# A change to a kernel

A Trainium2 kernel in raw Bass. Each change is traced through the code before it is run; then its result is given, and at the end why.

## The inputs

The reference program's inputs, by name, type and shape:

~~~text
L0_attn_x: float32 [16, 512, 256]
L0_attn_Wq: float32 [256, 256]
L0_attn_Wkv_short: float32 [256, 512]
L0_attn_Wkv_long: float32 [256, 512]
L0_attn_Wo: float32 [256, 256]
L0_attn_mix_weight: float32 []
L0_attn_decay_factor: float32 []
L0_ffn_wf: float32 [256, 256]
L0_ffn_uf: float32 [256, 256]
L0_ffn_bf: float32 [256]
L0_ffn_wi: float32 [256, 256]
L0_ffn_ui: float32 [256, 256]
L0_ffn_bi: float32 [256]
L0_ffn_wc: float32 [256, 256]
L0_ffn_uc: float32 [256, 256]
L0_ffn_bc: float32 [256]
L0_ffn_wo: float32 [256, 256]
L0_ffn_uo: float32 [256, 256]
L0_ffn_bo: float32 [256]
L0_ffn_in_c: float32 [256]
~~~

## The kernel

This version passes the check below. Parts that the changes do not touch are left out, as marked.

~~~python
import concourse.bass as bass
from concourse import mybir
from concourse.alu_op_type import AluOpType as ALU
from contextlib import ExitStack
F32 = mybir.dt.float32
F32R = mybir.dt.float32r
BF16 = mybir.dt.bfloat16
ACT = mybir.ActivationFunctionType
B, L, H = 16, 512, 256
P = 128
NH = 16
HD = H // NH
TC = L // P
KC = H // P
GH = 4
GATES = 3
UNITS = 2 * NH // GH
SLOTS = UNITS * TC
RING = 4
AHEAD = 8
SCALE = 0.25
LEAD = 3
BACK = 4
EPS = 1e-5
BIAS_ROW = 3 * HD
NB = 2 * (TC - 1) + 1
MAX_ROW = BIAS_ROW + NB
ROWS = MAX_ROW + 2
HALF = P // 2
TINY = 2.0 ** -20
VW = HD + 1
VHALF = 8 * VW + HD - 1
TASKS = {0: ("v", 2, 0), 3: ("v", 3, 0), 4: ("ot", 0, -1), 7: ("ot", 1, -1), 8: ("xt", 0, 1), 11: ("xt", 1, 1),
         12: ("kq", 0, 1), 15: ("kq", 1, 1), 16: ("kq", 2, 1), 19: ("wo", 0, -1), 20: ("wo", 1, -1),
         23: ("v", 0, 1), 24: ("v", 1, 1), 27: ("kq", 3, 1), 28: ("kq", 4, 1), 31: ("kq", 5, 1),
         2: ("pvt", UNITS - 1, -1)}
TASKS |= {4 * u + 6: ("pvt", u, 0) for u in range(UNITS - 1)}
TASKS |= {4 * u - 3: ("shift", u, 0) for u in range(1, UNITS)} | {SLOTS - 3: ("shift", 0, 1)}
NORM_SLOT = 25
COUNT = {"v": 4, "ot": 2, "wo": 2, "xt": 2, "kq": 6, "pvt": UNITS, "shift": UNITS}
def exists(b):
    return not isinstance(b, int) or 0 <= b < B
def wait(eng, sem, b, per, k):
    value = b * per + k
    if isinstance(value, int) and value <= 0:
        return
    eng.wait_ge(sem, value)
def bodies(body):
    for b in range(-1, B + 1):
        body(b)
def unit_of(b, u):
    return (b, u) if u < UNITS else (b + 1, u - UNITS)
def attention_phase(nc, shared, x, x1, Wq, Wks, Wkl, Wo, mix, decay, wx, uc, gate_bias, wo, uo, bo, in_c, ident, tri, eye, qrows, krows, kab):
    ctx = ExitStack()
    with ctx:
        sb = lambda n, s, d=F32: ctx.enter_context(nc.sbuf_tensor(n, s, d))
        pb = lambda n, s: ctx.enter_context(nc.psum_tensor(n, s, F32))
        sem = lambda n: ctx.enter_context(nc.semaphore(n))
        w_hi, w_lo = sb("w_hi", [P, 4, KC, H], F32R), sb("w_lo", [P, 4, KC, H], F32R)
        wv_hi, wv_lo = sb("wv_hi", [P, KC, 2, 2, P], F32R), sb("wv_lo", [P, KC, 2, 2, P], F32R)
        x_in, probs, id_sb, x1_stored = shared.x_step, shared.probs, shared.ident, shared.x1_stored
        x_res = sb("x_res", [P, TC, H])
        xt_h, xt_l = sb("xt_h", [P, KC, L], F32R), sb("xt_l", [P, KC, L], F32R)
        kq_h, kq_l = sb("kq_h", [P, 3, 2, L], F32R), sb("kq_l", [P, 3, 2, L], F32R)
        k_op = [sb(f"k_op{i}", [P, GH // 2, L], F32R) for i in range(RING)]
        q_op = [sb(f"q_op{i}", [P, GH // 2, L], F32R) for i in range(RING)]
        vals = sb("vals", [P, TC, 2, 2, VHALF])
        maxes = sb("maxes", [P, 2, 2, GH // 2, TC])
        shift_rows = sb("shift_rows", [GH * TC, 2, P], F32R)
        pv_sb = sb("pv_sb", [P, 2, L])
        rden = sb("rden", [P, 2, TC, GH])
        o_att = [sb(f"o_att{a}", [P, TC, NH, HD]) for a in range(2)]
        o_sum = sb("o_sum", [P, TC, H])
        ot_h, ot_l = sb("ot_h", [P, KC, L], F32R), sb("ot_l", [P, KC, L], F32R)
        res = sb("res", [P, TC, H])
        stats, mv = sb("stats", [P, TC, 6]), sb("mv", [P, TC, 2])
        veps, rstd, nmr = (sb(n, [P, TC]) for n in ("veps", "rstd", "nmr"))
        consts = sb("consts", [P, 3, TC])
        tri_sb, tri_b = sb("tri_sb", [P, 2, 2, P]), sb("tri_b", [P, 2, 2, P], BF16)
        eye_sb, eye_b = sb("eye_sb", [P, HALF]), sb("eye_b", [P, HALF], BF16)
        small = sb("small", [P, 16])
        MIX, DECAY, EXPM, DENOM, LONG, SHORT, C, ABS, FAR, NEAR, LAM, INV, SIGN, R = (small[:, i:i + 1] for i in range(14))
        TMP = small[:, 14:15]
        kab_sb = sb("kab_sb", [ROWS - BIAS_ROW, 4])
        NR = ROWS - BIAS_ROW
        stage = probs[:, :, :, :].rearrange("p a h n -> p (a h n)")
        st_q = stage[:, 0:512].rearrange("p (k n) -> p k n", k=KC)
        st_kv = [stage[:, 512 + 1024 * a:1536 + 1024 * a].rearrange("p (k n) -> p k n", k=KC) for a in range(2)]
        st_o = stage[:, 2560:3072].rearrange("p (k n) -> p k n", k=KC)
        rows_in = o_sum[:, :, :].rearrange("p t n -> p (t n)")
        rows_tmp = res[:, :, :].rearrange("p t n -> p (t n)")
        rows_out = ot_h[:, :, :].rearrange("p k n -> p (k n)")
        rows_h = ot_l[:, :, :].rearrange("p k n -> p (k n)")
        b_ps = [pb(f"b_ps{i}", [P, 2, L]) for i in range(2)]
        a_ps = [pb(f"a_ps{i}", [P, L]) for i in range(2)]
        pv_ps = pb("pv_ps", [P, L])
        work = pb("work", [P, L])
        const_in, rows_set, setup, ones_set, exp_mix = map(sem, ("const_in", "rows_set", "setup", "ones_set", "exp_mix"))
        x_loaded, res_loaded = map(sem, ("x_loaded", "res_loaded"))
        k_loaded = [sem(f"k_loaded{i}") for i in range(RING)]
        q_loaded = [sem(f"q_loaded{i}") for i in range(RING)]
        shift_loaded = [sem(f"shift_loaded{i}") for i in range(2)]
        full = {n: sem(f"{n}_full") for n in COUNT}
        b_full, a_full, pv_full = map(sem, ("b_full", "a_full", "pv_full"))
        a_reduced, exp_done, pv_copied = map(sem, ("a_reduced", "exp_done", "pv_copied"))
        xt_hi, kq_hi, ot_hi = map(sem, ("xt_hi", "kq_hi", "ot_hi"))
        rden_done, osum_done, bn_done, mv_done = map(sem, ("rden_done", "osum_done", "bn_done", "mv_done"))
        ln_step, normed = map(sem, ("ln_step", "normed"))
        done = {n: sem(f"{n}_done") for n in COUNT}
        w_hi_done, w_lo_done, rows_made, scales = map(sem, ("w_hi_done", "w_lo_done", "rows_made", "scales"))
        N_ROWS, N_SCALES, N_SETUP = 4, 13, 2
        weights = [(w_hi[:, 0, :, :], w_lo[:, 0, :, :], st_q, 1.0),
                   (w_hi[:, 1, :, :], w_lo[:, 1, :, :], st_kv[0][:, :, 0:H], 1.0),
                   (w_hi[:, 2, :, :], w_lo[:, 2, :, :], st_kv[1][:, :, 0:H], INV)]
        weights += [(wv_hi[:, k, :, a, :], wv_lo[:, k, :, a, :], st_kv[a][:, k, H:2 * H].rearrange("p (f n) -> p f n", f=2),
# ... lines 116 to 119 left out
        def _(sp):
# ... lines 121 to 128 left out
            for i in range(RING):
                for at in (0, HALF):
                    copy_words(q_op[i][at + BIAS_ROW:at + MAX_ROW, :, :],
                               rows_h[0:NB, 0:L].unsqueeze(1).to_broadcast([NB, GH // 2, L])).then_inc(rows_set, 16)
                    copy_words(k_op[i][at + BIAS_ROW:at + ROWS, :, :],
                               rows_out[0:NR, i % 2 * L:(i % 2 + 1) * L].unsqueeze(1).to_broadcast([NR, GH // 2, L])).then_inc(rows_set, 16)
            def load_rows(dst, h, part, half, pos, order, s):
                at = pos + HD * h
                for r, src in enumerate(order):
                    to = HALF * (h % 2) + HD * r
                    copy_words(dst[to:to + HD, h // 2, :], src[at:at + HD, part, half, :]).then_inc(s, 16)
            def projected(b, n):
                if isinstance(b, int):
                    wait(sp, done["kq"], b, 6, n)
            def load_k(b, u, h):
                if exists(b):
                    g, att = u // 2, u % 2
                    if h == 0:
                        projected(b, 3 * (g // 2) + 2 * att + 1)
                        wait(sp, b_full, b, 2 * SLOTS, 8 * (u - RING + 1))
                    load_rows(k_op[u % RING], h, 2 * att, g // 2, 64 * (g % 2), (kq_h, kq_l, kq_h), k_loaded[u % RING])
            def load_q(b, g, h):
                if exists(b):
                    if h == 0:
                        projected(b, 3 * (g // 2) + 2)
                        wait(sp, b_full, b, 2 * SLOTS, 2 * (8 * g - 14))
                    load_rows(q_op[g], h, 1, g // 2, 64 * (g % 2), (kq_h, kq_h, kq_l), q_loaded[g])
            def body(b):
                for s in range(SLOTS):
                    first = isinstance(b, int) and b == -1
                    if s % 4 == 0 and not (first and s == 20) or first and s == 18:
                        for h in range(GH):
                            load_k(*unit_of(b, (s + 3) // 4 + 3), h)
                    if s % 8 == 2:
                        bb, u = unit_of(b, (s + 14) // 4)
                        for h in range(GH):
                            load_q(bb, u // 2, h)
                    if s in TASKS and TASKS[s][0] == "shift":
                        _, u, off = TASKS[s]
                        bb = b + off
                        if exists(bb):
                            wait(sp, done["shift"], bb, UNITS, u + 1)
                            row = MAX_ROW + u % 2
                            copy_words(q_op[u // 2][row:row + HALF + 1:HALF, :, :].rearrange("r h (t n) -> r (h t) n", n=P),
                                       shift_rows[:, u % 2, :]).then_inc(shift_loaded[u % 2], 16)
            bodies(body)
            sp.wait_ge(full["xt"], 2 * B)
            sp.wait_ge(x1_stored, 16 + 16 * (B - 1))
            sp.dma_start(x_in[:, :, :], x1[0].rearrange("(c p) n -> p c n", p=P)).then_inc(shared.x_in, 16)
            sp.wait_ge(pv_full, B * SLOTS)
            for g, w in enumerate((wo, uo)):
                sp.dma_start(shared.stage_o[:, g, :, :], w.rearrange("(k p) n -> p k n", p=P)).then_inc(shared.output_in, 16)
# ... lines 181 to 188 left out
        def _(pool):
# ... lines 190 to 193 left out
            def body(b):
                bb = b - 1
                if exists(bb):
                    wait(pool, done["pvt"], bb, UNITS, UNITS)
                    pool.tensor_tensor(o_sum[:, :, :], o_att[0][:, :, :, :].rearrange("p t h d -> p t (h d)"),
                                       o_att[1][:, :, :, :].rearrange("p t h d -> p t (h d)"), ALU.add).then_inc(osum_done, 1)
                    wait(pool, mv_done, bb, TC, TC)
                    pool.tensor_tensor(veps[:, :], mv[:, :, 1], consts[:, 0, :], ALU.add).then_inc(ln_step, 1)
                    wait(pool, ln_step, bb, 4, 3 + 1)
                    pool.tensor_tensor(rstd[:, :], veps[:, :], consts[:, 1, :], ALU.pow).then_inc(ln_step, 1)
                    pool.tensor_tensor(nmr[:, :], mv[:, :, 0], consts[:, 2, :], ALU.mult).then_inc(ln_step, 1)
                    wait(pool, ln_step, bb, 4, 3 + 3)
                    pool.tensor_tensor(nmr[:, :], nmr[:, :], rstd[:, :], ALU.mult).then_inc(ln_step, 1)
            bodies(body)
        @block.scalar
        def _(act):
            act.dma_start(x_in[:, :, :], x[0].rearrange("(t p) n -> p t n", p=P)).then_inc(x_loaded, 16)
            act.wait_ge(const_in, 12 * 16)
            act.activation(EXPM, MIX, ACT.Exp, scale=-1.0).then_inc(exp_mix, 1)
            act.wait_ge(scales, N_SCALES)
            for hi, _, value, factor in weights:
                act.activation(hi, value, ACT.Copy, scale=factor).then_inc(w_hi_done, 1)
            def exp_pair(b, s, hp):
                wait(act, b_full, b, 2 * SLOTS, 2 * s + hp + 1)
                wait(act, pv_full, b, SLOTS, s - 1)
                act.activation(probs[:, s % 2, 2 * hp:2 * hp + 2, :], b_ps[hp][:, :, :], ACT.Exp,
                               scale=LAM if s // 4 % 2 else 1.0).then_inc(exp_done, 1)
            def part_or_values(b, s):
                if s not in TASKS or not exists(b + TASKS[s][2]):
                    return
                kind, n, off = TASKS[s]
                bb = b + off
                if kind in ("xt", "kq", "ot"):
                    dst, ready, scale = {"xt": (xt_h[:, n % 2, :], xt_hi, 1.0), "ot": (ot_h[:, n % 2, :], ot_hi, 1.0),
                                         "kq": (kq_h[:, n % 3, n // 3, :], kq_hi, SCALE if n % 3 == 1 else 1.0)}[kind]
                    wait(act, full[kind], bb, COUNT[kind], n + 1)
                    act.activation(dst, work[:, :], ACT.Copy, scale=scale).then_inc(ready, 1)
                if kind == "v":
                    wait(act, full["v"], bb, 4, n + 1)
                    if n == 2:
                        wait(act, pv_full, bb, SLOTS, 0)
                    for j in range(2):
                        src = work[:, 256 * j:256 * j + 256].rearrange("p (a h d) -> p a h d", a=2, d=HD)
                        dst = vals[:, 2 * (n % 2) + j, n // 2, :, 0:8 * VW].rearrange("p a (h e) -> p a h e", e=VW)[:, :, :, 0:HD]
                        act.activation(dst, src, ACT.Copy).then_inc(done["v"], 1)
            def body(b):
                for s in range(SLOTS):
                    if s == 1 and exists(b) and exists(b + 1):
                        act.dma_start(x_in[:, :, :], x[b + 1].rearrange("(t p) n -> p t n", p=P)).then_inc(x_loaded, 16)
                    if s == 21 and exists(b):
                        wait(act, done["wo"], b, 2, 0)
                        act.dma_start(x_res[:, :, :], x[b].rearrange("(t p) n -> p t n", p=P)).then_inc(res_loaded, 16)
                    if exists(b):
                        exp_pair(b, s, 0)
                    part_or_values(b, s)
                    if exists(b):
                        exp_pair(b, s, 1)
                    if 0 <= s - NORM_SLOT < TC and exists(b - 1):
                        t = s - NORM_SLOT
                        wait(act, ln_step, b - 1, 4, 3 + 4)
                        act.activation(res[:, t, :], res[:, t, :], ACT.Identity, bias=nmr[:, t:t + 1],
                                       scale=rstd[:, t:t + 1]).then_inc(normed, 1)
                        if t == TC - 1:
                            wait(act, normed, b - 1, TC, TC)
                            act.dma_start(x1[b - 1].rearrange("(t p) n -> p t n", p=P), res[:, :, :]).then_inc(x1_stored, 16)
                    if s % 4 == 0:
                        bb, u = (b, s // 4 - 1) if s else (b - 1, UNITS - 1)
                        if exists(bb):
                            wait(act, pv_full, bb, SLOTS, 4 * u + 4)
                            act.activation(pv_sb[:, u % 2, :], pv_ps[:, :], ACT.Copy).then_inc(pv_copied, 1)
            bodies(body)
        @block.vector
        def _(dve):
            made = {rows_made: 0, scales: 0}
            def step(count, *instructions):
                for i in instructions:
                    i.then_inc(count, 1)
                made[count] += len(instructions)
                dve.wait_ge(count, made[count])
# ... lines 273 to 287 left out
            def rows_of_bias():
                step(rows_made, dve.tensor_scalar(rows_out[0:NR, L:2 * L], rows_in[0:NR, L:2 * L], kab_sb[:, 2:3], None, ALU.mult),
                     dve.tensor_copy(rows_out[0:NR, 0:L], rows_in[0:NR, 0:L]),
                     dve.tensor_copy(rows_h[0:NB, 0:L], rows_tmp[0:NB, 0:L]),
                     dve.memset(TMP, 0.0))
                assert made[rows_made] == N_ROWS
# ... lines 294 to 297 left out
            def weights_rest(pieces):
                for n in pieces:
                    hi, lo, value, factor = weights[n]
                    dve.wait_ge(w_hi_done, n + 1)
                    dve.scalar_tensor_tensor(lo, value, factor, hi.bitcast(F32), ALU.mult, ALU.subtract).then_inc(w_lo_done, 1)
            weights_rest(range(3))
            def rest(dst, hi, sem_hi, kind, bb, n, scale):
                wait(dve, sem_hi, bb, COUNT[kind], n + 1)
                dve.scalar_tensor_tensor(dst, work[:, :], scale, hi.bitcast(F32), ALU.mult, ALU.subtract).then_inc(done[kind], 1)
            def body(b):
                for s in range(SLOTS):
                    if isinstance(b, int) and b == -1 and s == 12:
                        rows_of_bias()
                    if isinstance(b, int) and b == -1 and s == 13:
                        weights_rest(range(3, len(weights)))
                        dve.tensor_scalar(tri_b[:, :, :, :], tri_sb[:, :, :, :], R, None, ALU.mult).then_inc(setup, 1)
                        dve.tensor_copy(eye_b[:, :], eye_sb[:, :]).then_inc(setup, 1)
                    if s == 22 and exists(b - 1):
                        wait(dve, bn_done, b - 1, TC, TC)
                    bb, u = unit_of(b, (s + AHEAD) // 4)
                    def reduce(h, bb=bb, u=u, s=s):
                        if exists(bb):
                            wait(dve, a_full, bb, 16 * UNITS, 16 * u + 4 * (s % 4) + h + 1)
                            dve.reduce_max(maxes[:, u % 2, h % 2, h // 2, s % 4:s % 4 + 1], a_ps[h % 2][:, :],
                                           mybir.AxisListType.X).then_inc(a_reduced, 1)
                    before = 2 if s in TASKS and TASKS[s][0] == "pvt" else 3
                    for h in range(before):
                        reduce(h)
                    if s in TASKS and exists(b + TASKS[s][2]):
                        kind, n, off = TASKS[s]
                        bb = b + off
                        if kind == "xt":
                            rest(xt_l[:, n, :], xt_h[:, n, :], xt_hi, kind, bb, n, 1.0)
                        if kind == "kq":
                            rest(kq_l[:, n % 3, n // 3, :], kq_h[:, n % 3, n // 3, :], kq_hi, kind, bb, n, SCALE if n % 3 == 1 else 1.0)
                        if kind == "ot":
                            rest(ot_l[:, n, :], ot_h[:, n, :], ot_hi, kind, bb, n, 1.0)
                        if kind == "shift":
                            wait(dve, full["shift"], bb, UNITS, n + 1)
                            wait(dve, shift_loaded[n % 2], bb, 16 * UNITS // 2, 16 * (n // 2))
                            dve.tensor_scalar(shift_rows[:, n % 2, :], work[0:GH * TC, 0:P], -1.0, None, ALU.mult).then_inc(done["shift"], 1)
                        if kind == "pvt":
                            g, att = n // 2, n % 2
                            o = work[:, :].rearrange("p (t h e) -> p t h e", t=TC, h=GH)
                            wait(dve, full["pvt"], bb, UNITS, n + 1)
                            dve.reciprocal(rden[:, att, :, :], o[:, :, :, HD]).then_inc(rden_done, 1)
                            wait(dve, rden_done, bb, UNITS, n + 1)
                            if n < 2:
                                wait(dve, osum_done, bb, 1, 0)
                            dve.tensor_tensor(o_att[att][:, :, GH * g:GH * g + GH, :], o[:, :, :, 0:HD],
                                              rden[:, att, :, :].unsqueeze(3).to_broadcast([P, TC, GH, HD]),
                                              ALU.mult).then_inc(done["pvt"], 1)
                        if kind == "wo":
                            wait(dve, full["wo"], bb, 2, n + 1)
                            wait(dve, res_loaded, bb, 16, 16)
                            wait(dve, x1_stored, bb, 16, 16)
                            r = res[:, 2 * n:2 * n + 2, :]
                            dve.tensor_tensor(r, work[:, :].rearrange("p (t n) -> p t n", t=2), x_res[:, 2 * n:2 * n + 2, :],
                                              ALU.add).then_inc(done["wo"], 1)
                            wait(dve, done["wo"], bb, 2, n + 1)
                            for j in range(2):
                                dve.bn_stats(stats[:, 2 * n + j, :], res[:, 2 * n + j, :]).then_inc(bn_done, 1)
                    for h in range(before, GH):
                        reduce(h)
                    if s == 22 and exists(b - 1):
                        for t in range(TC):
                            dve.bn_aggr(mv[:, t, :], stats[:, t, :]).then_inc(mv_done, 1)
            bodies(body)
        @block.tensor
        def _(pe):
            pe.wait_ge(const_in, 12 * 16)
            def three(out, lhs, rhs):
                last = None
                pairs = [(k, a, c) for k in range(KC) for a, c in ((0, 0), (1, 0), (0, 1))]
                for i, (k, a, c) in enumerate(pairs):
                    last = pe.matmul(out, lhs(a, k), rhs(c, k), start=(i == 0), stop=(i == len(pairs) - 1))
                return last
            def diagonal(bank, which, h, chunk, last):
                at = HALF * (h % 2)
                for half in range(2):
                    yield pe.matmul(bank[:, P * chunk + HALF * half:P * chunk + HALF * half + HALF], tri_b[at:at + HALF, which, half, :],
                                    eye_b[at:at + HALF, :], start=False, stop=last and half == 1)
            def score_pair(b, s, hp):
                u, c = s // 4, s % 4
                q, k = q_op[u // 2], k_op[u % RING]
                if c == 0 and hp == 0:
                    wait(pe, shift_loaded[u % 2], b, 16 * UNITS // 2, 16 * (u // 2 + 1))
                wait(pe, exp_done, b, 2 * SLOTS, 2 * s + hp - 1)
                rows = MAX_ROW + 1 + u % 2
                for j in range(2):
                    last = pe.matmul(b_ps[hp][:, j, :], k[HALF * j:HALF * j + rows, hp, P * c:P * c + P], q[HALF * j:HALF * j + rows, hp, :],
                                     start=True, stop=u % 2 == 0)
                if u % 2:
                    for pair in zip(*(diagonal(b_ps[hp][:, j, :], 1, j, c, True) for j in range(2))):
                        last = pair[1]
                last.then_inc(b_full, 1)
            def score_for_max(b, s, h):
                bb, u = unit_of(b, (s + AHEAD) // 4)
                c = s % 4
                if not exists(bb):
                    return
                q, k = q_op[u // 2], k_op[u % RING]
                if c == 0 and h == 0:
                    wait(pe, k_loaded[u % RING], bb, 384, 192 * (u // RING + 1))
                    wait(pe, q_loaded[u // 2], bb, 192, 192)
                    if isinstance(bb, int) and bb == 0 and u == 0:
                        pe.wait_ge(rows_set, 16 * 4 * RING)
                        pe.wait_ge(setup, N_SETUP)
                        pe.wait_ge(ones_set, 1)
                wait(pe, a_reduced, bb, 16 * UNITS, 16 * u + 4 * c + h - 1)
                at = HALF * (h % 2)
                last = pe.matmul(a_ps[h % 2][:, :], q[at:at + MAX_ROW, h // 2, P * c:P * c + P], k[at:at + MAX_ROW, h // 2, :],
                                 start=True, stop=u % 2 == 0)
                if u % 2:
                    for last in diagonal(a_ps[h % 2][:, :], 0, h, c, True):
                        pass
                last.then_inc(a_full, 1)
            def weigh(b, s):
                u, c = s // 4, s % 4
                g, att = u // 2, u % 2
                wait(pe, exp_done, b, 2 * SLOTS, 2 * s + 2)
                if c == 0:
                    wait(pe, pv_copied, b, UNITS, u)
                    if u in (0, UNITS // 2):
                        wait(pe, done["v"], b, 8, 4 if u == 0 else 8)
                for h in range(GH):
                    at = VW * (GH * (g % 2) + h)
                    last = pe.matmul(pv_ps[32 * h:32 * h + 32, :], vals[:, c, g // 2, att, at:at + 32], probs[:, s % 2, h, :],
                                     start=(c == 0), stop=(c == TC - 1))
                last.then_inc(pv_full, 1)
            def work_task(b, s):
                kind, n, off = TASKS[s]
                bb = b + off
                if not exists(bb):
                    return
                for back in range(1, SLOTS + 1):
                    at, ob = (s - back, b) if s >= back else (s - back + SLOTS, b - 1)
                    if isinstance(ob, int) and ob < -1:
                        break
                    if at in TASKS and exists(ob + TASKS[at][2]):
                        k0, n0, off0 = TASKS[at]
                        per, m = (8, 2 * n0 + 2) if k0 == "v" else (COUNT[k0], n0 + 1)
                        wait(pe, done[k0], ob + off0, per, m)
                        break
                if kind == "xt":
                    wait(pe, x_loaded, bb, 16, 16)
                    for t in range(TC):
                        last = pe.transpose(work[:, P * t:P * t + P], x_in[:, t, P * n:P * n + P], id_sb[:, :])
                if kind == "kq":
                    w, half = (1, 0, 2)[n % 3], n // 3
                    if isinstance(bb, int) and bb == 0 and n == 0:
                        pe.wait_ge(w_lo_done, 3)
                    wait(pe, done["xt"], bb, 2, 2)
                    last = three(work[:, :], lambda a, k: (w_hi, w_lo)[a][:, w, k, P * half:P * half + P],
                                 lambda a, k: (xt_h, xt_l)[a][:, k, :])
                if kind == "v":
                    wait(pe, done["xt"], bb, 2, 2)
                    if isinstance(bb, int) and bb == 0 and n == 0:
                        pe.wait_ge(w_lo_done, len(weights))
                    for j in range(2):
                        t = 2 * (n % 2) + j
                        last = three(work[:, 256 * j:256 * j + 256], lambda a, k: (xt_h, xt_l)[a][:, k, P * t:P * t + P],
                                     lambda a, k: (wv_hi, wv_lo)[a][:, k, n // 2, :, :])
                if kind == "ot":
                    wait(pe, osum_done, bb, 1, 1)
                    for t in range(TC):
                        last = pe.transpose(work[:, P * t:P * t + P], o_sum[:, t, P * n:P * n + P], id_sb[:, :])
                if kind == "wo":
                    wait(pe, done["ot"], bb, 2, 2)
                    for j in range(2):
                        t = 2 * n + j
                        last = three(work[:, 256 * j:256 * j + 256], lambda a, k: (ot_h, ot_l)[a][:, k, P * t:P * t + P],
                                     lambda a, k: (w_hi, w_lo)[a][:, 3, k, :])
                if kind == "pvt":
                    wait(pe, pv_copied, bb, UNITS, n + 1)
                    for t in range(TC):
                        last = pe.transpose(work[:, P * t:P * t + P], pv_sb[:, n % 2, P * t:P * t + P], id_sb[:, :])
                if kind == "shift":
                    wait(pe, a_reduced, bb, 16 * UNITS, 16 * n + 16)
                    last = pe.transpose(work[0:GH * TC, 0:P], maxes[:, n % 2, :, :, :].rearrange("p a h t -> p (a h t)"), id_sb[:, :])
                last.then_inc(full[kind], 1)
            def body(b):
                for s in range(SLOTS):
                    if exists(b):
                        score_pair(b, s, 0)
                    score_for_max(b, s, 0)
                    score_for_max(b, s, 1)
                    if s in TASKS:
                        work_task(b, s)
                    if exists(b):
                        score_pair(b, s, 1)
                    score_for_max(b, s, 2)
                    score_for_max(b, s, 3)
                    bb, ss = (b, s - 1) if s else (b - 1, SLOTS - 1)
                    if exists(bb):
                        weigh(bb, ss)
            bodies(body)
class Shared:
    def __init__(self, nc, ctx):
        sb = lambda n, s: ctx.enter_context(nc.sbuf_tensor(n, s, F32))
        sem = lambda n: ctx.enter_context(nc.semaphore(n))
        self.ident = sb("ident_sb", [P, P])
        self.x_step = sb("x_step", [P, TC, H])
        self.bias_in, self.c_in, self.bo_row = sb("bias_in", [P, GATES, KC]), sb("c_in", [P, KC]), sb("bo_row", [P, H])
        self.probs = sb("probs", [P, 2, GH, L])
        stage = self.probs[:, :, :, :].rearrange("p a h n -> p (a h n)")
        self.stage_w = stage[:, 0:1536].rearrange("p (g k n) -> p g k n", g=GATES, k=KC)
        self.stage_u = stage[:, 1536:3072].rearrange("p (g k n) -> p g k n", g=GATES, k=KC)
        self.stage_o = stage[:, 3072:4096].rearrange("p (g k n) -> p g k n", g=2, k=KC)
        self.x1_stored, self.x_in, self.output_in, self.wx_in, self.uc_in, self.params_in = map(
            sem, ("x1_stored", "x_step_in", "output_in", "wx_in", "uc_in", "params_in"))
def recurrence_phase(nc, shared, x1, out):
    T = B
    ctx = ExitStack()
    with ctx:
        sb = lambda n, s, d=F32: ctx.enter_context(nc.sbuf_tensor(n, s, d))
        pb = lambda n, s: ctx.enter_context(nc.psum_tensor(n, s, F32))
        sem = lambda n: ctx.enter_context(nc.semaphore(n))
# ... lines 516 to 528 left out
        consts, fence = sb("consts2", [P, 3, TC]), sb("fence", [P, 1])
        gate_ps = [pb(f"gate_ps{i}", [P, L]) for i in range(GATES * KC)]
        work = [pb(f"work2_{i}", [P, L]) for i in range(2)]
        w_hi, w_lo, biased, state_set, state_hi_set, xs_full, xs_hi, xs_lo = map(sem, (
            "w2_hi_done", "w2_lo_done", "biased", "state_set", "state_hi_set", "xs_full", "xs_hi", "xs_lo"))
# ... lines 534 to 545 left out
        def rounds(eng, round_of_steps):
            round_of_steps(0, True, False)
            with eng.Fori(1, T // BACK - 1) as r:
                round_of_steps(r, False, False)
            round_of_steps(T // BACK - 1, False, True)
        @block.sync
        def _(sp):
            sp.wait_ge(shared.x1_stored, 16 + 16 * B)
            for t in range(BACK):
                sp.dma_start(x_back[:, t, :, :], tokens(x1[t])).then_inc(in_back[t], 16)
            for t in range(T):
                if t + BACK < T:
                    sp.wait_ge(sum_done, t + 1)
                    sp.dma_start(x_back[:, t % BACK, :, :], tokens(x1[t + BACK])).then_inc(in_back[t % BACK], 16)
                sp.wait_ge(normed, TC * (t + 1))
                sp.dma_start(tokens(out[t]), summed[:, t % BACK, :, :]).then_inc(stored[t % BACK], 16)
            for i in range(BACK):
                sp.wait_ge(stored[i], 16 * T // BACK)
        @block.gpsimd
        def _(pool):
# ... lines 566 to 570 left out
            def add_state(t):
                pool.tensor_tensor(hpre[:, t, 1:TC, :], hpre[:, t, 1:TC, :], c_out[:, 1:TC, :], ALU.add).then_inc(pool_added, 1)
            def scales(r, i, first):
                t = r * BACK + i
                if not first:
                    pool.wait_ge(normed, t * TC - (BACK - 1) * TC)
                pool.wait_ge(mv_done, t * TC + TC)
                pool.tensor_tensor(veps[:, i, :], mv[:, i, :, 1], consts[:, 0, :], ALU.add).then_inc(ln_step, 1)
                pool.wait_ge(ln_step, t * 4 + 3 + 1)
                pool.tensor_tensor(rstd[:, i, :], veps[:, i, :], consts[:, 1, :], ALU.pow).then_inc(ln_step, 1)
                pool.tensor_tensor(nmr[:, i, :], mv[:, i, :, 0], consts[:, 2, :], ALU.mult).then_inc(ln_step, 1)
                pool.wait_ge(ln_step, t * 4 + 3 + 3)
                pool.tensor_tensor(nmr[:, i, :], nmr[:, i, :], rstd[:, i, :], ALU.mult).then_inc(ln_step, 1)
            def round_of_steps(r, first, last):
                for i in range(BACK):
                    if i + LEAD < BACK or not last:
                        add_state(r * BACK + i + LEAD)
                    scales(r, i, first)
# ... lines 589 to 592 left out
        def _(act):
            def weight_hi(n):
                loaded, loads, hi, _, value, factor = pieces[n]
                act.wait_ge(loaded, 16 * loads)
                act.activation(hi, value, ACT.Copy, scale=factor).then_inc(w_hi, 1)
            def gate(t, n):
                k, g = n // GATES, n % GATES
                act.wait_ge(gate_full, t * 6 + n + 1)
                act.activation(act_out[:, k, g, :], gate_ps[n][:, :], ACT.Tanh, bias=bias[:, g, k:k + 1],
                               scale=0.5 if g < 2 else 1.0).then_inc(gate_done, 1)
            def state_hi(t, k):
                act.wait_ge(s_done, t * 2 + k + 1)
                act.activation(s_h[:, k, :], state[:, k, :], ACT.Copy).then_inc(s_hi, 1)
            def step_hi(t, k):
                act.wait_ge(xs_full, t * 2 + k + 1)
                act.activation(xt_h[:, k, :], work[k][:, :], ACT.Copy).then_inc(xs_hi, 1)
            def keep_hpre(t):
                act.wait_ge(hp_full, t * 2 + 1)
                act.activation(hpre[:, t, 0:2, :], work[0][:, :].rearrange("p (c n) -> p c n", c=2), ACT.Copy).then_inc(hp_done, 1)
            def load_step(t):
                act.dma_start(x_step[:, :, :], tokens(x1[t])).then_inc(x_in, 16)
# ... lines 614 to 639 left out
            with act.Fori(0, T - 3) as t:
                step(t, True, True, True)
            step(T - 3, True, True, False)
            step(T - 2, True, False, False)
            step(T - 1, False, False, False)
            def tanh_out(t):
                act.wait_ge(pool_added, t + 1)
                act.wait_ge(dve_added, t + 1)
                act.activation(hpre[:, t, :, :], hpre[:, t, :, :], ACT.Tanh).then_inc(tanh_done, 1)
            def normalise(r, i):
                t = r * BACK + i
                act.wait_ge(ln_step, t * 4 + 3 + 4)
                for c in range(TC):
                    act.activation(summed[:, i, c, :], summed[:, i, c, :], ACT.Identity, bias=nmr[:, i, c:c + 1],
                                   scale=rstd[:, i, c:c + 1]).then_inc(normed, 1)
            def round_of_steps(r, first, last):
                for i in range(BACK):
                    if i + LEAD < BACK or not last:
                        tanh_out(r * BACK + i + LEAD)
                    normalise(r, i)
# ... lines 660 to 663 left out
        def _(dve):
            def weight_lo(n):
                _, _, hi, lo, value, factor = pieces[n]
                dve.wait_ge(w_hi, n + 1)
                dve.scalar_tensor_tensor(lo, value, factor, hi.bitcast(F32), ALU.mult, ALU.subtract).then_inc(w_lo, 1)
            def step_lo(t, k):
                dve.wait_ge(xs_hi, t * 2 + k + 1)
                dve.tensor_tensor(xt_l[:, k, :], work[k][:, :], xt_h[:, k, :].bitcast(F32), ALU.subtract).then_inc(xs_lo, 1)
            def keep_hpre(t):
                dve.wait_ge(hp_full, t * 2 + 2)
                dve.tensor_copy(hpre[:, t, 2:4, :], work[1][:, :].rearrange("p (c n) -> p c n", c=2)).then_inc(hp_done, 1)
            def keep_state(t, k):
                dve.wait_ge(gate_done, t * 6 + 3 * k + 1)
                dve.scalar_tensor_tensor(keep[:, k, :], act_out[:, k, 0, :], 1.0, state[:, k, :], ALU.add, ALU.mult).then_inc(kept, 1)
            def add_gain(t, k):
                dve.wait_ge(gate_done, t * 6 + 3 * k + 3)
                dve.scalar_tensor_tensor(gain[:, k, :], act_out[:, k, 1, :], 1.0, act_out[:, k, 2, :], ALU.add, ALU.mult).then_inc(gained, 1)
                dve.wait_ge(kept, t * 2 + k + 1)
                dve.wait_ge(gained, t * 2 + k + 1)
                dve.scalar_tensor_tensor(state[:, k, :], keep[:, k, :], 0.5, gain[:, k, :], ALU.mult, ALU.add).then_inc(s_done, 1)
            def state_lo(t, k):
                dve.wait_ge(s_hi, t * 2 + k + 1)
                dve.tensor_tensor(s_l[:, k, :], state[:, k, :], s_h[:, k, :].bitcast(F32), ALU.subtract).then_inc(s_lo, 1)
# ... lines 687 to 707 left out
            def step(t, more, further):
                keep_state(t, 0)
                add_gain(t, 0)
                keep_state(t, 1)
                state_lo(t, 0)
                add_gain(t, 1)
                state_lo(t, 1)
                if more:
                    keep_hpre(t + 1)
                if further:
                    step_lo(t + 2, 0)
                    step_lo(t + 2, 1)
            with dve.Fori(0, T - 2) as t:
                step(t, True, True)
            step(T - 2, True, False)
            step(T - 1, False, False)
            for i in range(2):
# ... lines 725 to 729 left out
            def add_state(t):
                dve.tensor_tensor(hpre[:, t, 0, :], hpre[:, t, 0, :], c_out[:, 0, :], ALU.add).then_inc(dve_added, 1)
            def add_x(r, i, first):
                t = r * BACK + i
                dve.wait_ge(tanh_done, t + 1)
                dve.wait_ge(in_back[i], r * 16 + 16)
                if not first:
                    dve.wait_ge(stored[i], r * 16)
                dve.tensor_tensor(summed[:, i, :, :], x_back[:, i, :, :], hpre[:, t, :, :], ALU.add).then_inc(sum_done, 1)
            def round_of_steps(r, first, last):
                for i in range(BACK):
# ... lines 741 to 744 left out
                    if i + 1 < BACK:
                        add_x(r, i + 1, first)
                    elif not last:
                        add_x(r + 1, 0, False)
                    if i + LEAD < BACK or not last:
                        add_state(t + LEAD)
                    if not first:
                        dve.wait_ge(ln_step, t * 4 - (BACK - 1) * 4 + 3)
                    dve.wait_ge(bn_done, t * TC + TC)
# ... lines 754 to 756 left out
            for t in range(LEAD):
                add_state(t)
            add_x(0, 0, True)
            rounds(dve, round_of_steps)
        @block.tensor
        def _(pe):
            parts = [(0, 0), (1, 0), (0, 1)]
            def transpose_step(t, first):
                pe.wait_ge(x_in, t * 16 + 16)
                for k in range(KC):
                    if not first:
                        pe.wait_ge(hp_done, t * 2)
                    for c in range(TC):
                        last = pe.transpose(work[k][:, P * c:P * c + P], x_step[:, c, P * k:P * k + P], id_sb[:, :])
                    last.then_inc(xs_full, 1)
            def tokens_by(i, lhs, w, done):
                for j in range(2):
                    c = 2 * i + j
                    terms = [(k, a, d) for k in range(KC) for a, d in parts]
                    for m, (k, a, d) in enumerate(terms):
                        last = pe.matmul(work[i][:, H * j:H * j + H], lhs[a][:, k, P * c:P * c + P], (wo_h, wo_l)[d][:, w, k, :],
                                         start=(m == 0), stop=(m == len(terms) - 1))
                last.then_inc(done, 1)
            def gates_of(n, k, lhs, rhs, start, stop):
                g, mc = n % GATES, n // GATES
                for m, (a, d) in enumerate(parts):
                    last = pe.matmul(gate_ps[n][:, :], lhs[a][:, g, k, P * mc:P * mc + P], rhs[d][:, k, :],
                                     start=start and m == 0, stop=stop and m == len(parts) - 1)
                return last
            def from_x(t, first):
                pe.wait_ge(xs_lo, t * 2 + 2)
# ... lines 788 to 793 left out
                for n in range(GATES * KC):
                    if not first:
                        pe.wait_ge(gate_done, t * 6 - 5 + n)
                    for k in range(KC):
                        gates_of(n, k, (wx_h, wx_l), (xt_h, xt_l), k == 0, False)
            def from_state(t):
                for k in range(KC):
                    pe.wait_ge(s_lo, t * 2 + k + 1)
                    for n in range(GATES * KC):
                        last = gates_of(n, k, (uc_h, uc_l), (s_h, s_l), False, k == KC - 1)
                        if k == KC - 1:
                            last.then_inc(gate_full, 1)
            transpose_step(0, True)
            from_x(0, True)
            transpose_step(1, False)
            pe.wait_ge(w_lo, 3)
# ... lines 810 to 821 left out
def build(nc, x, Wq, Wkv_short, Wkv_long, Wo, mix, decay, wx, uc, gate_bias, wo, uo, bo, in_c,
          ident, tri, eye, qrows, krows, kab, out):
    x1 = nc.dram_tensor("x1_dram", [B, L, H], F32, kind="Internal").ap()
    with ExitStack() as ctx:
        shared = Shared(nc, ctx)
        attention_phase(nc, shared, x, x1, Wq, Wkv_short, Wkv_long, Wo, mix, decay, wx, uc, gate_bias, wo, uo, bo, in_c,
                        ident, tri, eye, qrows, krows, kab)
        recurrence_phase(nc, shared, x1, out)
def constants():
    import numpy as np
    pos = np.arange(L, dtype=np.float32)
    chunk = np.arange(L) // P
    rows = ROWS - BIAS_ROW
    q = np.zeros((NB, L), np.float32)
    k = np.zeros((rows, 2, L), np.float32)
    for n in range(1, TC):
        before, own = (chunk < n).astype(np.float32), (chunk == n).astype(np.float32)
        q[2 * n - 2], q[2 * n - 1] = before, before * (pos - P * n)
        k[2 * n - 2, 1], k[2 * n - 1, 1] = -2 * own * (pos - P * n), 2 * own
    q[NB - 1], k[NB - 1, 1] = 1, pos - L // 2
    k[NB, 0], k[NB + 1, 1] = 1, 1
    kab = np.zeros((rows, 2), np.float32)
    kab[:NB, 0], kab[NB:, 1] = 1, 1
    later = -2 * np.maximum(np.arange(P)[None, :] - np.arange(P)[:, None], 0).astype(np.float32)
    both = np.stack([later.T, later]).reshape(2, 2, P // 2, P).transpose(2, 0, 1, 3)
    return {"ident": np.eye(P, dtype=np.float32), "tri": np.concatenate([both, both]),
            "eye": np.concatenate([np.eye(P // 2, dtype=np.float32)] * 2), "qrows": q, "krows": k.reshape(rows, 2 * L), "kab": kab}
def kernel(**inputs):
    import numpy as np
# ... lines 851 to 864 left out
    args = [nc.dram_tensor(k, v.shape, mybir.dt.from_np(v.dtype), kind="ExternalInput").ap() for k, v in arrays.items()]
    out = nc.dram_tensor("out", (B, L, H), F32, kind="ExternalOutput").ap()
    build(nc, *args, out)
    result = run_bass_kernel_spmd(nc, [arrays], core_ids=[0])
    return result.results[0]["out"]
~~~

## The check

Each version is built for the chip and then run in the instruction-level simulator with its race detector on. The run must end, and the outputs must be finite and agree with the reference within bounds. A version can fail by a data race, a semaphore race, a deadlock, NaN or inf, wrong values, a read of memory that it has not written, or a refusal by the build. The simulator fills memory that was never written with NaN and refuses most reads of bytes that still belong to an earlier tile. The race detector takes semaphore waits and drains, with what follows from them, as order. Queue order serves between TensorE's matmuls and transposes, except in the row-tile case below; on another engine it does not order a compute instruction's write after an earlier compute instruction's read, whatever the distance. It also counts as data races, when nothing orders them, two engines on one PSUM bank and 32-partition quadrant, reads included; two matmuls from different row tiles of one tiling mode into one bank and quadrant; and two Pool instructions in which different Q7 cores both read or both write the same 16 partitions, the cores being counted from each operand's start partition. A wait on an engine's compute instruction covers its earlier compute instructions. Most reads of SBUF or PSUM bytes last written under another tensor's name are refused, padding included.

## Change 1, to the kernel above

~~~diff
--- before.py
+++ after.py
@@ -19,6 +19,7 @@
 RING = 4
 AHEAD = 8
 SCALE = 0.25
+PAIRS = 3
 LEAD = 3
 BACK = 4
 EPS = 1e-5
@@ -48,6 +49,8 @@
 def bodies(body):
     for b in range(-1, B + 1):
         body(b)
+def pair_of(b, s, i):
+    return (4 * (b * SLOTS + s) + i) % PAIRS
 def unit_of(b, u):
     return (b, u) if u < UNITS else (b + 1, u - UNITS)
 def attention_phase(nc, shared, x, x1, Wq, Wks, Wkl, Wo, mix, decay, wx, uc, gate_bias, wo, uo, bo, in_c, ident, tri, eye, qrows, krows, kab):
@@ -91,8 +94,7 @@
         rows_tmp = res[:, :, :].rearrange("p t n -> p (t n)")
         rows_out = ot_h[:, :, :].rearrange("p k n -> p (k n)")
         rows_h = ot_l[:, :, :].rearrange("p k n -> p (k n)")
-        b_ps = [pb(f"b_ps{i}", [P, 2, L]) for i in range(2)]
-        a_ps = [pb(f"a_ps{i}", [P, L]) for i in range(2)]
+        pairs_ps = [pb(f"pair_ps{i}", [P, 2, L]) for i in range(PAIRS)]
         pv_ps = pb("pv_ps", [P, L])
         work = pb("work", [P, L])
         const_in, rows_set, setup, ones_set, exp_mix = map(sem, ("const_in", "rows_set", "setup", "ones_set", "exp_mix"))
@@ -216,7 +218,7 @@
             def exp_pair(b, s, hp):
                 wait(act, b_full, b, 2 * SLOTS, 2 * s + hp + 1)
                 wait(act, pv_full, b, SLOTS, s - 1)
-                act.activation(probs[:, s % 2, 2 * hp:2 * hp + 2, :], b_ps[hp][:, :, :], ACT.Exp,
+                act.activation(probs[:, s % 2, 2 * hp:2 * hp + 2, :], pairs_ps[pair_of(b, s, 2 * hp)][:, :, :], ACT.Exp,
                                scale=LAM if s // 4 % 2 else 1.0).then_inc(exp_done, 1)
             def part_or_values(b, s):
                 if s not in TASKS or not exists(b + TASKS[s][2]):
@@ -315,14 +317,12 @@
                     if s == 22 and exists(b - 1):
                         wait(dve, bn_done, b - 1, TC, TC)
                     bb, u = unit_of(b, (s + AHEAD) // 4)
-                    def reduce(h, bb=bb, u=u, s=s):
+                    def reduce(hp, bb=bb, u=u, s=s):
                         if exists(bb):
-                            wait(dve, a_full, bb, 16 * UNITS, 16 * u + 4 * (s % 4) + h + 1)
-                            dve.reduce_max(maxes[:, u % 2, h % 2, h // 2, s % 4:s % 4 + 1], a_ps[h % 2][:, :],
+                            wait(dve, a_full, bb, 8 * UNITS, 8 * u + 2 * (s % 4) + hp + 1)
+                            dve.reduce_max(maxes[:, u % 2, :, hp, s % 4], pairs_ps[pair_of(b, s, 2 * hp + 1)][:, :, :],
                                            mybir.AxisListType.X).then_inc(a_reduced, 1)
-                    before = 2 if s in TASKS and TASKS[s][0] == "pvt" else 3
-                    for h in range(before):
-                        reduce(h)
+                    reduce(0)
                     if s in TASKS and exists(b + TASKS[s][2]):
                         kind, n, off = TASKS[s]
                         bb = b + off
@@ -357,8 +357,7 @@
                             wait(dve, done["wo"], bb, 2, n + 1)
                             for j in range(2):
                                 dve.bn_stats(stats[:, 2 * n + j, :], res[:, 2 * n + j, :]).then_inc(bn_done, 1)
-                    for h in range(before, GH):
-                        reduce(h)
+                    reduce(1)
                     if s == 22 and exists(b - 1):
                         for t in range(TC):
                             dve.bn_aggr(mv[:, t, :], stats[:, t, :]).then_inc(mv_done, 1)
@@ -377,41 +376,55 @@
                 for half in range(2):
                     yield pe.matmul(bank[:, P * chunk + HALF * half:P * chunk + HALF * half + HALF], tri_b[at:at + HALF, which, half, :],
                                     eye_b[at:at + HALF, :], start=False, stop=last and half == 1)
-            def score_pair(b, s, hp):
+            def scores_of(b, s, hp):
                 u, c = s // 4, s % 4
                 q, k = q_op[u // 2], k_op[u % RING]
+                banks = pairs_ps[pair_of(b, s, 2 * hp)]
                 if c == 0 and hp == 0:
                     wait(pe, shift_loaded[u % 2], b, 16 * UNITS // 2, 16 * (u // 2 + 1))
-                wait(pe, exp_done, b, 2 * SLOTS, 2 * s + hp - 1)
+                wait(pe, a_reduced, b, 2 * SLOTS, 2 * (s + AHEAD - 1) + hp + 1)
                 rows = MAX_ROW + 1 + u % 2
                 for j in range(2):
-                    last = pe.matmul(b_ps[hp][:, j, :], k[HALF * j:HALF * j + rows, hp, P * c:P * c + P], q[HALF * j:HALF * j + rows, hp, :],
+                    last = pe.matmul(banks[:, j, :], k[HALF * j:HALF * j + rows, hp, P * c:P * c + P], q[HALF * j:HALF * j + rows, hp, :],
                                      start=True, stop=u % 2 == 0)
-                if u % 2:
-                    for pair in zip(*(diagonal(b_ps[hp][:, j, :], 1, j, c, True) for j in range(2))):
-                        last = pair[1]
-                last.then_inc(b_full, 1)
-            def score_for_max(b, s, h):
+                return last, banks
+            def scores_for_max(b, s, hp):
                 bb, u = unit_of(b, (s + AHEAD) // 4)
                 c = s % 4
-                if not exists(bb):
-                    return
                 q, k = q_op[u // 2], k_op[u % RING]
-                if c == 0 and h == 0:
+                banks = pairs_ps[pair_of(b, s, 2 * hp + 1)]
+                if c == 0 and hp == 0:
                     wait(pe, k_loaded[u % RING], bb, 384, 192 * (u // RING + 1))
                     wait(pe, q_loaded[u // 2], bb, 192, 192)
                     if isinstance(bb, int) and bb == 0 and u == 0:
                         pe.wait_ge(rows_set, 16 * 4 * RING)
                         pe.wait_ge(setup, N_SETUP)
                         pe.wait_ge(ones_set, 1)
-                wait(pe, a_reduced, bb, 16 * UNITS, 16 * u + 4 * c + h - 1)
-                at = HALF * (h % 2)
-                last = pe.matmul(a_ps[h % 2][:, :], q[at:at + MAX_ROW, h // 2, P * c:P * c + P], k[at:at + MAX_ROW, h // 2, :],
-                                 start=True, stop=u % 2 == 0)
-                if u % 2:
-                    for last in diagonal(a_ps[h % 2][:, :], 0, h, c, True):
-                        pass
-                last.then_inc(a_full, 1)
+                wait(pe, exp_done, b, 2 * SLOTS, 2 * s + hp)
+                for j in range(2):
+                    at = HALF * j
+                    last = pe.matmul(banks[:, j, :], q[at:at + MAX_ROW, hp, P * c:P * c + P], k[at:at + MAX_ROW, hp, :],
+                                     start=True, stop=u % 2 == 0)
+                return last, banks
+            def diagonals(banks, which, c):
+                for pair in zip(*(diagonal(banks[:, j, :], which, j, c, True) for j in range(2))):
+                    last = pair[1]
+                return last
+            def scores(b, s, hp):
+                c, short = s % 4, s // 4 % 2
+                here, later = exists(b), exists(unit_of(b, (s + AHEAD) // 4)[0])
+                if here:
+                    b_last, b_banks = scores_of(b, s, hp)
+                    if not short:
+                        b_last.then_inc(b_full, 1)
+                if later:
+                    a_last, a_banks = scores_for_max(b, s, hp)
+                    if not short:
+                        a_last.then_inc(a_full, 1)
+                if short and here:
+                    diagonals(b_banks, 1, c).then_inc(b_full, 1)
+                if short and later:
+                    diagonals(a_banks, 0, c).then_inc(a_full, 1)
             def weigh(b, s):
                 u, c = s // 4, s % 4
                 g, att = u // 2, u % 2
@@ -473,21 +486,15 @@
                     for t in range(TC):
                         last = pe.transpose(work[:, P * t:P * t + P], pv_sb[:, n % 2, P * t:P * t + P], id_sb[:, :])
                 if kind == "shift":
-                    wait(pe, a_reduced, bb, 16 * UNITS, 16 * n + 16)
+                    wait(pe, a_reduced, bb, 8 * UNITS, 8 * n + 8)
                     last = pe.transpose(work[0:GH * TC, 0:P], maxes[:, n % 2, :, :, :].rearrange("p a h t -> p (a h t)"), id_sb[:, :])
                 last.then_inc(full[kind], 1)
             def body(b):
                 for s in range(SLOTS):
-                    if exists(b):
-                        score_pair(b, s, 0)
-                    score_for_max(b, s, 0)
-                    score_for_max(b, s, 1)
+                    scores(b, s, 0)
                     if s in TASKS:
                         work_task(b, s)
-                    if exists(b):
-                        score_pair(b, s, 1)
-                    score_for_max(b, s, 2)
-                    score_for_max(b, s, 3)
+                    scores(b, s, 1)
                     bb, ss = (b, s - 1) if s else (b - 1, SLOTS - 1)
                     if exists(bb):
                         weigh(bb, ss)
~~~

### Trace

1. The diff, in order.
 - `PAIRS = 3` and `pair_of` are new: a rotating index `(4 * (b * 32 + s) + i) % 3`, with SLOTS = 32 and UNITS = 8.
 - `b_ps` (2 × 2 banks) and `a_ps` (2 × 1 bank) become `pairs_ps`, three tensors [P, 2, 512] F32.
 - `exp_pair` on ScalarE reads `pairs_ps[pair_of(b, s, 2 * hp)]`.
 - `reduce` on VectorE now takes a pair of heads: it reads i = 2·hp + 1, writes `maxes[:, u % 2, :, hp, s % 4]`, and counts 8 per unit on `a_full` and `a_reduced`.
 - In the vector body, `before` goes; `reduce(0)` precedes the task and `reduce(1)` follows it.
 - On TensorE, `scores_of` waits on `a_reduced` and no longer on `exp_done`; `scores_for_max` waits on `exp_done` and no longer on `a_reduced`; diagonals are issued after both groups.
 - The shift task waits for `8 * n + 8`.

2. PSUM space. Three pairs take 6 banks, and `pv_ps` and `work` take one each: 8 banks, exactly the 8 of 2 KiB per partition that the Trainium skill gives under PSUM. Each matmul writes `banks[:, j, :]`, 512 fp32, one bank. The allocation fits.

3. Is the reduction's shape legal? The input is [128, 2, 512], reduced along X to [128, 2]; the output slice `maxes[:, u % 2, :, hp, s % 4]` is [128, 2]. Head h = 2·hp + j was at `[h % 2, h // 2]`, that is `[j, hp]`, and the new slice puts j on the free axis at hp. The order read by the shift transpose is unchanged. One PSUM input to VectorE is legal.

4. Could two row tiles meet in one bank? In both groups head j uses partitions from 64·j and writes bank j of the pair. `diagonal` also starts at `HALF * (h % 2)` with h = j and writes `banks[:, j, :]`. Whatever pair the rotation gives, bank j is only ever written by row tile j. Closed by `banks[:, j, :]` with `at = HALF * j`.

5. Accumulation. Each bank's first matmul has `start=True`, and the diagonals follow with `start=False`. With b and a groups interleaved for short units, do they share a pair? Indices differ by 1 modulo 3, so they do not, and neither clears the other's bits.

6. The steady state of the rotation. Use number g = 4·(32b + s) + i has pair g % 3, so its predecessor is g − 3.
 - i = 0 (scores, hp 0): predecessor is i = 1 of slot s − 1, a max pair with hp 0.
 - i = 2: predecessor is i = 3 of slot s − 1, a max pair with hp 1.
 - i = 1: predecessor is i = 2 of slot s − 1, exp with hp 1.
 - i = 3: predecessor is i = 0 of the same slot, exp with hp 0.
 Max pair (s, hp) of body b has zero-based number 2·(32b + s + 8) + hp, so the i = 0 and i = 2 waits need 64b + 2·(s + 7) + hp + 1. The code has `2 * (s + AHEAD - 1) + hp + 1` with b·64: equal. For i = 1 the count is 2(s − 1) + 2 = 2s, and for i = 3 it is 2s + 1; the code has `2 * s + hp`: equal. In a middle body, say b = 5, s = 10, all four uses have their predecessor's reader finished. These waits hold where every one of the four uses exists.

7. The prologue, where only max pairs exist. At b = −1, `exists(b)` is false, so `scores_of` is not called. `unit_of(-1, (24 + 8) // 4)` gives (0, 0), so `scores_for_max` starts at s = 24 and runs through s = 31. Its only buffer wait is `wait(pe, exp_done, b, 2 * SLOTS, 2 * s + hp)`: for b = −1, s = 31, hp = 1 the value is −64 + 63 = −1, so `value <= 0` returns without a wait for all these slots. What then guards a pair that a previous max pair used? Pairs by hand:
 - s = 24, hp 0: g = −31, pair 2. hp 1: g = −29, pair 1.
 - s = 25, hp 0: g = −27, pair 0. hp 1: g = −25, pair 2.
 - s = 26, hp 0: g = −23, pair 1. hp 1: g = −21, pair 0.
 So at s = 25, hp 1, TensorE writes pair 2, which VectorE's `reduce(0)` of slot 24 reads.

8. Does some other TensorE wait in between cover that reduction? After the s = 24, hp 0 matmuls come the s = 24 task `("v", 1, 1)`, its waits being `done["v"]` of the preceding task, incremented by ScalarE, and `done["xt"]`, already reached; then s = 24 hp 1, with no positive wait; `weigh` is not called, since b = −1 does not exist. At s = 25, the `k_loaded` and `q_loaded` waits need c == 0, but c is 1. The task is `("shift", 7, 0)` with bb = −1, which returns. So nothing up to the s = 25 hp 1 matmul depends on `a_reduced`. ScalarE's v copies depend on `full["v"]` and never on the reduction either.

9. The reduction itself waits for `a_full` ≥ 1, which orders it after the write, but nothing orders the next write after it. The TensorE `start=True` matmul and the VectorE read lie on the same two banks, all four quadrants. This is an unordered write after read, and also two engines on one bank and quadrant, which the Trainium skill's PSUM page says must be kept apart by semaphores. The removed wait on `a_reduced` in `score_for_max` was the ordering; its successor names only `exp_done`.

10. The epilogue. At b = 15, s = 24 and later, bb = 16 does not exist, so no max pairs are issued; `a_reduced` ends at 16 · 64 = 1024. `scores_of(15, 24, 1)` waits for 960 + 62 + 2 = 1024, reached. `scores_of(15, 25, 0)` waits for 960 + 2·32 + 1 = 1025. No increment can reach that, so TensorE stops there and the attention phase never ends. This is certain too, but lies at the far end of the run.

11. Remaining places. The shift wait `8 * n + 8` matches eight reductions per unit. The reuse of `maxes[:, u % 2]` is covered because the vector queue waits on `full["shift"]` at slot 4u − 3 before unit u + 2 reduces at slot 4u. Interleaving of ScalarE and TensorE in a slot is free of a cycle: the hp 1 max pair needs exp (s, 0), whose `b_full` was issued in `scores(b, s, 0)`.

12. Weighing. Two faults stand: the unguarded reuse of pair 2 at b = −1, s = 25, and the unreachable count 1025 at b = 15, s = 25. The race concerns order and not timing, and it is met in the prologue, long before the hang. The forecast is a data race on the score banks, with the deadlock behind it.

Verdict before the run: it fails with a data race (chance of passing: 2 in 100).

### Result

The version failed with a data race.

~~~text
PsumBankConflict: PSUM bank conflict (core 0): DVE READ(pair_ps2) and the earlier PE WRITE(pair_ps2) both use PSUM bank 4, partitions 0-31, and nothing orders them: the earlier instruction is PE instruction #57 and engine DVE is only synchronized with PE instructions through #40.
Prior Instruction I-10978 :  PE Matmult out=[dt.float32@pair_ps2_set:[[1024, 128], [1, 512]]] in=[dt.float32r@k_op0_set+512:[[1024, 55], [1, 512]], dt.float32r@q_op0_set+640:[[1024, 55], [1, 128]]] start_tensor_calc=True stop_tensor_calc=True tile_size=(64, 128) tile_position=(0, 0) 
Current Instruction I-7314 : DVE TensorReduce wait:S[a_full]>=1 out=[dt.float32@maxes_set:[[32, 128], [8, 2]]] in=[dt.float32@pair_ps2_set:[[1024, 128], [512, 2], [1, 512]]] op=AluOpType.max axis=AxisListType.X  update:S[a_reduced]++1
~~~

## Trying a fix

Steps 7 to 9 found it: PE #57 is the write to pair_ps2 at b = -1, s = 25, hp = 1, and `S[a_full]>=1` marks slot 24's `reduce(0)`. Max pairs need an `a_reduced` wait; step 10's count 1025 needs a cap, and score pairs then need `exp_done`.

~~~diff
--- before.py
+++ after.py
@@ -383,5 +383,6 @@
                 if c == 0 and hp == 0:
                     wait(pe, shift_loaded[u % 2], b, 16 * UNITS // 2, 16 * (u // 2 + 1))
-                wait(pe, a_reduced, b, 2 * SLOTS, 2 * (s + AHEAD - 1) + hp + 1)
+                wait(pe, a_reduced, b, 2 * SLOTS, min(2 * (s + AHEAD - 1) + hp + 1, 2 * SLOTS * (B - b)))
+                wait(pe, exp_done, b, 2 * SLOTS, 2 * (s - 1) + hp)
                 rows = MAX_ROW + 1 + u % 2
                 for j in range(2):
@@ -402,4 +403,5 @@
                         pe.wait_ge(ones_set, 1)
                 wait(pe, exp_done, b, 2 * SLOTS, 2 * s + hp)
+                wait(pe, a_reduced, b, 2 * SLOTS, 2 * (s + AHEAD - 1) + hp)
                 for j in range(2):
                     at = HALF * j
~~~

With one kind of use present, a pair returns after three uses of that kind. The new counts name that third-last reader: 1 at b = -1, s = 25, hp = 1, and 15 * 64 + 48 at b = 15, s = 25, hp = 0. The cap stops at 1024. In middle bodies both added waits follow from existing ones, so they close no cycle. The remaining risk is a fault in left-out lines or in a place that the first message hid. Chance of passing: 88 in 100.

The patched version passed the check.

The run confirms that the patched version passes the whole check in the simulator; it was not run on a chip. The patch cures the fault: each skipped reuse gets a wait for its real reader, and the rotation over three pairs stays whole. It gives up no overlap, since the other added waits already follow from existing ones. Neither edit was tested alone, so the run does not prove that the cap and the added `exp_done` wait are each needed.

## Why change 1 failed

The deciding rule is semaphore order per PSUM bank and quadrant. It stands in the check and on the Trainium skill's PSUM page, which reports hardware error 1004 and wrong data. Before the change, `wait(pe, a_reduced, bb, 16 * UNITS, 16 * u + 4 * c + h - 1)` protected the banks. A chip is exposed in two ways: if the accesses overlap, they collide on the bank, and if the write comes first, the maximum comes from overwritten scores.

The trace in hindsight. The forecast was right, and by the real cause. Steps 7 and 8 decided it: they hold on the skipped `exp_done` wait, the reuse of pair 2, and the absence of another covering wait on TensorE.

The deadlock of step 10 follows from the code, but no run shows it, because the race ended the failing run first. In the patched version the count that TensorE waits for at b = 15, s = 25 is 1024, and the run ends.

To carry over. When separate PSUM buffers become one rotation shared by two consumers, work out each use's predecessor again in the prologue and epilogue, where one kind of use is missing. Check there both that the wait's value is positive wherever a reader must be waited for, and that its count can be reached.
